# A change to a kernel

A Trainium2 kernel in raw Bass. Each change is traced through the code before it is run; then its result is given, and at the end why.

## The inputs

From the reference program:

~~~python
kernel_name = 'mk_cond_resid_d1_seqx_r4_b29770'
_drawn_inputs = setup_inputs
def setup_inputs(seed: int=0):
    np.random.seed(seed)
    _w = jnp.asarray
    def _rec_inputs():
        import jax
        import jax.numpy as jnp
        _rk = jax.random.key(seed)
        x = -0.000125 + 0.9999 * jax.random.normal(jax.random.fold_in(_rk, 1), (8, 256, 256), jnp.float32)
        _lenS = 256 - jax.random.randint(jax.random.fold_in(_rk, 7), (8,), 0, max(1, 256 // 4) + 1, jnp.int32)
        _lenS2 = 256 - jax.random.randint(jax.random.fold_in(_rk, 8), (8,), 0, max(1, 256 // 4) + 1, jnp.int32)
        cond_1024 = -0.00493535 + 1.00056 * jax.random.normal(jax.random.fold_in(_rk, 11), (8, 256), jnp.float32)
        return (x, cond_1024)
    x, cond_1024 = _rec_inputs()
    def _L0_cond_setup():
        import jax, jax.numpy as jnp
        import numpy as np
        def _lstm(x, h0, Wx, Wh, b):
            H = h0.shape[1]
            xW = jnp.einsum('ntd,dk->ntk', x, Wx) + b
            c0 = jnp.zeros_like(h0)
            def step(carry, xw_t):
                prev_h, prev_c = carry
                a = xw_t + prev_h @ Wh
                i = jax.nn.sigmoid(a[:, :H])
                f = jax.nn.sigmoid(a[:, H:2 * H])
                o = jax.nn.sigmoid(a[:, 2 * H:3 * H])
                g = jnp.tanh(a[:, 3 * H:])
                next_c = f * prev_c + i * g
                next_h = o * jnp.tanh(next_c)
                return ((next_h, next_c), next_h)
            _, hs = jax.lax.scan(step, (h0, c0), jnp.swapaxes(xW, 0, 1))
            return jnp.swapaxes(hs, 0, 1)
        key = jax.random.key(seed)
        k_x, k_h0, k_wx, k_wh = jax.random.split(key, 4)
        N, T, D, H = (64, 128, 256, 256)
        x = jax.random.normal(k_x, (N, T, D), dtype=jnp.float32)
        h0 = jax.random.normal(k_h0, (N, H), dtype=jnp.float32)
        Wx = jax.random.normal(k_wx, (D, 4 * H), dtype=jnp.float32) / jnp.sqrt(jnp.float32(D))
        Wh = jax.random.normal(k_wh, (H, 4 * H), dtype=jnp.float32) / jnp.sqrt(jnp.float32(H))
        b = jnp.zeros((4 * H,), dtype=jnp.float32)
        return {'x': x, 'h0': h0, 'Wx': Wx, 'Wh': Wh, 'b': b}
    _L0_cond_all = _L0_cond_setup()
    _L0_cond_in = {k: v for k, v in _L0_cond_all.items() if k in ('Wx', 'Wh', 'b')}
    del _L0_cond_all
    return {'x': x, 'cond_1024': cond_1024, 'L0_cond_Wx': _L0_cond_in['Wx'], 'L0_cond_Wh': _L0_cond_in['Wh'], 'L0_cond_b': _L0_cond_in['b']}
def setup_inputs(seed=0):
    import zlib
    import numpy as np
    out = dict(_drawn_inputs(seed))
    spreads = {'L0_cond_b': (0.0, 0.1)}
    factors = {'cond_1024': 4.727}
    for name, (base, spread) in spreads.items():
        noise = np.random.default_rng([zlib.crc32(name.encode()), seed]).standard_normal(out[name].shape)
        drawn = base * np.exp(spread * noise) if base else spread * noise
        out[name] = jnp.asarray(drawn.astype(out[name].dtype))
    for name, factor in factors.items():
        out[name] = (out[name] * factor).astype(out[name].dtype)
    return out
~~~

## The kernel

This version passes the check below.

~~~python
from contextlib import ExitStack
import concourse.bass as bass
from concourse import mybir
F32 = mybir.dt.float32
ALU = mybir.AluOpType
ACT = mybir.ActivationFunctionType
def lstm_residual_kernel(nc, x, cond, Wx, Wh, b, out):
    N, T, D = x.shape
    HID = cond.shape[1]
    P = 128
    U = 32
    NJ = P // U
    NC = HID // P
    NM = 4 * NC
    I, F, O, G = range(4)
    BLOCK = P // N
    NBLK = T // BLOCK
    IFG = 3 * N
    STEP = NM * N
    assert D == HID and NC == 2 and T % BLOCK == 0
    AT = {I: 0, F: N, G: 2 * N}
    PARTS = [slice(0, IFG), slice(IFG, 2 * IFG), slice(2 * IFG, STEP)]
    H0_AT, B_AT = NC * P, NC * P + NC * N
    GAIN = {I: 2.0, F: 2.0, O: 2.0, G: 4.0}
    x_blocks = x.rearrange("n (k t) d -> k t n d", t=BLOCK)
    out_blocks = out.rearrange("n (k t) d -> k t n d", t=BLOCK)
    with ExitStack() as ctx:
        def sb(name, shape, dt=F32):
            return ctx.enter_context(nc.sbuf_tensor(name, shape, dt))
        def pb(name):
            return ctx.enter_context(nc.psum_tensor(name, [P, 512], F32))
        def sem(name):
            return ctx.enter_context(nc.semaphore(name))
        wx = sb("wx", [P, NC, 4 * HID])
        wh = sb("wh", [P, NC, 4 * HID])
        b_in = sb("b_in", [NM, P])
        bias = sb("bias", [P, NM])
        ident = sb("ident", [P, P])
        x_all = sb("x_all", [P, NBLK, D])
        cond_in = sb("cond_in", [N, HID])
        xT = [sb(f"xT{i}", [P, NC, P]) for i in range(2)]
        xproj = [sb(f"xproj{i}", [P, BLOCK, STEP]) for i in range(2)]
        h0T = sb("h0T", [P, NC, N])
        hist = [sb(f"hist{i}", [P, NC, BLOCK, N]) for i in range(2)]
        gates = sb("gates", [P, 2, NC, 4 * N])
        tanh_o = sb("tanh_o", [P, NC, N])
        products = sb("products", [P, NC, 2 * N])
        tanh_c = sb("tanh_c", [P, NC, N])
        gates_ps = [[pb(f"gates_ps{k}{part}") for part in range(3)] for k in range(2)]
        proj_ps = pb("proj_ps")
        turn_ps = pb("turn_ps")
        def c_ps(t, c):
            return gates_ps[t % 2][c][:, IFG:IFG + N]
        wx_loaded = [sem(f"wx_loaded{c}") for c in range(NC)]
        wh_loaded = sem("wh_loaded")
        b_loaded = sem("b_loaded")
        cond_loaded = sem("cond_loaded")
        x_loaded = [sem(f"x_loaded{i}") for i in range(3)]
        y_stored = sem("y_stored")
        ident_set = sem("ident_set")
        c_zeroed = sem("c_zeroed")
        bias_set = sem("bias_set")
        wh_scaled = sem("wh_scaled")
        x_turned = sem("x_turned")
        xT_ready = sem("xT_ready")
        h0_ready = sem("h0_ready")
        proj_done = sem("proj_done")
        xproj_ready = sem("xproj_ready")
        ifg_done = [sem(f"ifg_done{c}") for c in range(NC)]
        o_done = sem("o_done")
        tanh_done = [sem(f"tanh_done{c}") for c in range(NC)]
        products_done = [sem(f"products_done{c}") for c in range(NC)]
        c_ready = [sem(f"c_ready{c}") for c in range(NC)]
        c_kept = sem("c_kept")
        tanh_c_done = [sem(f"tanh_c_done{c}") for c in range(NC)]
        h_ready = [sem(f"h_ready{c}") for c in range(NC)]
        h_turned = sem("h_turned")
        y_ready = sem("y_ready")
        def x_is_loaded(engine, k):
            if k < 2:
                engine.wait_ge(x_loaded[k], 16)
            else:
                engine.wait_ge(x_loaded[2], 16 * (NBLK - 2))
        def piece_at(k, s):
            i = s + 2
            return (k + 1, i // NC, i % NC) if i < BLOCK else (k + 2, (i - BLOCK) // NC, i % NC)
        block = ctx.enter_context(nc.Block())
        @block.sync
        def _(sp):
            sp.dma_start(x_all[:, 0, :], x_blocks[0]).then_inc(x_loaded[0], 16)
            sp.dma_start(cond_in[:, :], cond[:, :]).then_inc(cond_loaded, 16)
            sp.dma_start(b_in[:, :], b.rearrange("(m p) -> m p", p=P)).then_inc(b_loaded, 16)
            sp.dma_start(x_all[:, 1, :], x_blocks[1]).then_inc(x_loaded[1], 16)
            sp.dma_start(wh[:, 1, :], Wh[P:2 * P, :]).then_inc(wh_loaded, 16)
            for k in range(2, NBLK):
                sp.dma_start(x_all[:, k, :], x_blocks[k]).then_inc(x_loaded[2], 16)
            for k in range(NBLK):
                sp.wait_ge(y_ready, k + 1)
                sp.dma_start(out_blocks[k], x_all[:, k, :]).then_inc(y_stored, 16)
            sp.wait_ge(y_stored, 16 * NBLK)
        @block.gpsimd
        def _(pool):
            nc.gpsimd.memset(ident[:, :], 0.0).then_inc(ident_set, 1)
            pool.wait_ge(ident_set, 1)
            nc.gpsimd.affine_select(out=ident[:, :], in_=ident[:, :], compare_op=ALU.not_equal, fill=1.0,
                                    base=0, pattern=[[-1, P]], channel_multiplier=1).then_inc(ident_set, 1)
        @block.scalar
        def _(act):
            for c in range(NC):
                act.dma_start(wx[:, c, :], Wx[P * c:P * (c + 1), :]).then_inc(wx_loaded[c], 16)
            act.dma_start(wh[:, 0, :], Wh[0:P, :]).then_inc(wh_loaded, 16)
            for t in range(T):
                for c in range(NC):
                    act.wait_ge(ifg_done[c], t + 1)
                    nc.scalar.activation(gates[:, t % 2, c, 0:IFG], gates_ps[t % 2][c][:, 0:IFG], ACT.Tanh, scale=0.25
                                         ).then_inc(tanh_done[c], 1)
                act.wait_ge(o_done, t + 1)
                nc.scalar.activation(tanh_o[:, :, :].rearrange("p c n -> p (c n)"), gates_ps[t % 2][2][:, 0:NC * N],
                                     ACT.Tanh, scale=0.25)
                for c in range(NC):
                    act.wait_ge(c_ready[c], t + 1)
                    nc.scalar.activation(tanh_c[:, c, :], c_ps(t, c), ACT.Tanh, scale=0.5).then_inc(tanh_c_done[c], 1)
        @block.vector
        def _(dve):
            def copy_xT(k):
                dve.wait_ge(x_turned, k + 1)
                nc.vector.tensor_copy(xT[k % 2][:, :, :].rearrange("p c r -> p (c r)"), turn_ps[:, 0:NC * P]
                                      ).then_inc(xT_ready, 1)
            def copy_proj(kb, m, ps):
                q, c = divmod(m, NC)
                at = 2 * IFG + N * c if q == O else IFG * c + AT[q]
                dve.wait_ge(proj_done, NM * kb + m + 1)
                nc.vector.tensor_scalar(xproj[kb % 2][:, :, at:at + N], ps[:, 0:P].rearrange("p (t n) -> p t n", n=N),
                                        GAIN[q], bias[:, m:m + 1], ALU.mult, ALU.add).then_inc(xproj_ready, 1)
            def add_x(k):
                dve.wait_ge(h_turned, k + 1)
                nc.vector.scalar_tensor_tensor(out=x_all[:, k, :], in0=turn_ps[:, NC * P:2 * NC * P], scalar=0.5,
                                               in1=x_all[:, k, :], op0=ALU.mult, op1=ALU.add).then_inc(y_ready, 1)
            def add_up(c, to):
                return nc.vector.scalar_tensor_tensor(out=to, in0=products[:, c, N:2 * N], scalar=0.5,
                                                      in1=products[:, c, 0:N], op0=ALU.mult, op1=ALU.add)
            def step(k, s):
                t = BLOCK * k + s
                def multiply(c):
                    g = gates[:, t % 2, c, :]
                    dve.wait_ge(tanh_done[c], t + 1)
                    nc.vector.scalar_tensor_tensor(out=products[:, c, :], in0=g[:, 0:2 * N], scalar=1.0,
                                                   in1=g[:, 2 * N:4 * N], op0=ALU.add, op1=ALU.mult
                                                   ).then_inc(products_done[c], 1)
                def new_c(c):
                    dve.wait_ge(products_done[c], t + 1)
                    add_up(c, c_ps(t, c)).then_inc(c_ready[c], 1)
                def keep_c(c):
                    add_up(c, gates[:, (t + 1) % 2, c, 3 * N:4 * N]).then_inc(c_kept, 1)
                def hidden(c):
                    dve.wait_ge(tanh_c_done[c], t + 1)
                    nc.vector.scalar_tensor_tensor(out=hist[k % 2][:, c, s, :], in0=tanh_o[:, c, :], scalar=1.0,
                                                   in1=tanh_c[:, c, :], op0=ALU.add, op1=ALU.mult
                                                   ).then_inc(h_ready[c], 1)
                multiply(0)
                new_c(0)
                multiply(1)
                keep_c(0)
                new_c(1)
                hidden(0)
                keep_c(1)
                hidden(1)
            nc.vector.memset(gates[:, 0, :, 3 * N:4 * N], 0.0).then_inc(c_zeroed, 1)
            copy_xT(0)
            nc.vector.tensor_scalar(h0T[:, :, :].rearrange("p c n -> p (c n)"), turn_ps[:, H0_AT:H0_AT + NC * N],
                                    2.0, None, ALU.mult).then_inc(h0_ready, 1)
            nc.vector.tensor_scalar(bias[:, 0:NC * G], turn_ps[:, B_AT:B_AT + NC * G], GAIN[I], None, ALU.mult
                                    ).then_inc(bias_set, 1)
            nc.vector.tensor_scalar(bias[:, NC * G:NM], turn_ps[:, B_AT + NC * G:B_AT + NM], GAIN[G], None, ALU.mult
                                    ).then_inc(bias_set, 1)
            dve.wait_ge(bias_set, 2)
            first_ps = [proj_ps, *gates_ps[0], *gates_ps[1], turn_ps]
            for m in range(NM):
                copy_proj(0, m, first_ps[m])
            dve.wait_ge(wh_loaded, 16 * NC)
            nc.vector.tensor_scalar(wh[:, :, G * HID:4 * HID], wh[:, :, G * HID:4 * HID], 2.0, None, ALU.mult
                                    ).then_inc(wh_scaled, 1)
            copy_xT(1)
            copy_proj(1, 0, proj_ps)
            dve.wait_ge(c_zeroed, 1)
            for k in range(NBLK):
                for s in range(BLOCK):
                    step(k, s)
                    if s % 2 == 1:
                        kb, m, c = piece_at(k, s)
                        if kb < NBLK:
                            copy_proj(kb, m, proj_ps)
                    if s == 4 and k >= 1:
                        add_x(k - 1)
                    if s == 10 and k + 2 < NBLK:
                        copy_xT(k + 2)
            add_x(NBLK - 1)
        @block.tensor
        def _(pe):
            def turn_x(k):
                x_is_loaded(pe, k)
                for c in range(NC):
                    last = nc.tensor.transpose(turn_ps[:, P * c:P * (c + 1)], x_all[:, k, P * c:P * (c + 1)], ident[:, :])
                return last
            def turn_h(k):
                for c in range(NC):
                    last = nc.tensor.transpose(turn_ps[:, P * (NC + c):P * (NC + c + 1)],
                                               hist[k % 2][:, c, :, :].rearrange("p t n -> p (t n)"), ident[:, :])
                last.then_inc(h_turned, 1)
            def project(kb, m, c, ps):
                return nc.tensor.matmul(ps[:, 0:P], wx[:, c, P * m:P * (m + 1)], xT[kb % 2][:, c, :],
                                        start=(c == 0), stop=(c == NC - 1), skip_group_check=True)
            def inject(k, s):
                t = BLOCK * k + s
                for part, cols in enumerate(PARTS):
                    for j in range(NJ):
                        nc.tensor.matmul(gates_ps[t % 2][part][U * j:U * (j + 1), 0:cols.stop - cols.start],
                                         ident[:, U * j:U * (j + 1)], xproj[k % 2][:, s, cols],
                                         start=True, stop=False, skip_group_check=True)
            def h_before(t, c):
                if t == 0:
                    return h0T[:, c, :]
                return hist[(t - 1) // BLOCK % 2][:, c, (t - 1) % BLOCK, :]
            def recur(t, c, part, q, to, at):
                for j in range(NJ):
                    col = HID * q + P * to + U * j
                    last = nc.tensor.matmul(gates_ps[t % 2][part][U * j:U * (j + 1), at:at + N], wh[:, c, col:col + U],
                                            h_before(t, c), start=False, stop=(c == NC - 1), skip_group_check=True)
                return last
            def step(k, s):
                t = BLOCK * k + s
                pe.wait_ge(h_ready[0], t) if t else pe.wait_ge(h0_ready, 1)
                for q in (I, F, G):
                    recur(t, 0, 0, q, 0, AT[q])
                for q in (I, F):
                    recur(t, 0, 1, q, 1, AT[q])
                if t:
                    pe.wait_ge(h_ready[1], t)
                for q in (I, F, G):
                    last = recur(t, 1, 0, q, 0, AT[q])
                last.then_inc(ifg_done[0], 1)
                recur(t, 0, 1, G, 1, AT[G])
                for q in (I, F, G):
                    last = recur(t, 1, 1, q, 1, AT[q])
                last.then_inc(ifg_done[1], 1)
                for c in range(NC):
                    for to in range(NC):
                        last = recur(t, c, 2, O, to, N * to)
                last.then_inc(o_done, 1)
                if s < BLOCK - 1:
                    inject(k, s + 1)
                elif k < NBLK - 1:
                    pe.wait_ge(xproj_ready, NM * (k + 2))
                    inject(k + 1, 0)
                kb, m, c = piece_at(k, s)
                if kb < NBLK:
                    if c == 0:
                        pe.wait_ge(xT_ready, kb + 1)
                        pe.wait_ge(xproj_ready, NM * kb + m)
                    last = project(kb, m, c, proj_ps)
                    if c == NC - 1:
                        last.then_inc(proj_done, 1)
                if s == 4 and k >= 1:
                    turn_h(k - 1)
                if s == 10 and k + 2 < NBLK:
                    turn_x(k + 2).then_inc(x_turned, 1)
            def warm_up(count):
                for _ in range(count):
                    nc.tensor.matmul(gates_ps[1][2][:, 0:P], ident[:, :], ident[:, :], start=True, stop=True)
            pe.wait_ge(ident_set, 2)
            warm_up(12)
            turn_x(0)
            pe.wait_ge(cond_loaded, 16)
            for c in range(NC):
                nc.tensor.transpose(turn_ps[:, H0_AT + N * c:H0_AT + N * (c + 1)], cond_in[:, P * c:P * (c + 1)],
                                    ident[0:N, 0:N])
            pe.wait_ge(b_loaded, 16)
            nc.tensor.transpose(turn_ps[:, B_AT:B_AT + NM], b_in[:, :], ident[0:NM, 0:NM]).then_inc(x_turned, 1)
            warm_up(4)
            pe.wait_ge(xT_ready, 1)
            pe.wait_ge(bias_set, 2)
            first_ps = [proj_ps, *gates_ps[0], *gates_ps[1], turn_ps]
            for c in range(NC):
                pe.wait_ge(wx_loaded[c], 16)
                for m in range(NM):
                    last = project(0, m, c, first_ps[m])
                    if c == NC - 1:
                        last.then_inc(proj_done, 1)
            pe.wait_ge(xproj_ready, NM)
            turn_x(1).then_inc(x_turned, 1)
            inject(0, 0)
            pe.wait_ge(xT_ready, 2)
            for c in range(NC):
                last = project(1, 0, c, proj_ps)
            last.then_inc(proj_done, 1)
            pe.wait_ge(wh_scaled, 1)
            for k in range(NBLK):
                for s in range(BLOCK):
                    step(k, s)
            pe.wait_ge(h_ready[0], T)
            pe.wait_ge(h_ready[1], T)
            turn_h(NBLK - 1)
_INS = ['x', 'cond_1024', 'L0_cond_Wx', 'L0_cond_Wh', 'L0_cond_b']
_OUTS = [((8, 256, 256), 'float32')]
def kernel(**inputs):
    import numpy as _np
    import concourse.bacc as _bacc
    from concourse import mybir as _mybir
    from concourse.bass_utils import run_bass_kernel_spmd as _run
    nc = _bacc.Bacc("TRN2", target_bir_lowering=False, num_devices=1)
    arrays, args = {}, []
    for name in _INS:
        a = _np.ascontiguousarray(inputs[name])
        arrays[f"in_{name}_dram"] = a
        args.append(nc.dram_tensor(f"in_{name}_dram", a.shape, _mybir.dt.from_np(a.dtype), kind="ExternalInput").ap())
    for i, (shape, dtype) in enumerate(_OUTS):
        dt = _mybir.dt.from_np(_np.dtype(dtype))
        args.append(nc.dram_tensor(f"out_{i}_dram", shape, dt, kind="ExternalOutput").ap())
    lstm_residual_kernel(nc, *args)
    r = _run(nc, [arrays], core_ids=[0])
    got = tuple(r.results[0][f"out_{i}_dram"] for i in range(len(_OUTS)))
    return got[0]
~~~

## The check

Each version is built for the chip and then run in the instruction-level simulator with its race detector on. The run must end, and the outputs must be finite and agree with the reference within bounds. A version can fail by a data race, a semaphore race, a deadlock, NaN or inf, wrong values, a read of memory that it has not written, or a refusal by the build. The simulator fills memory that was never written with NaN and refuses most reads of bytes that still belong to an earlier tile. The race detector takes semaphore waits and drains, with what follows from them, as order. Queue order serves between TensorE's matmuls and transposes, except in the row-tile case below; on another engine it does not order a compute instruction's write after an earlier compute instruction's read, whatever the distance. It also counts as data races, when nothing orders them, two engines on one PSUM bank and 32-partition quadrant, reads included; two matmuls from different row tiles of one tiling mode into one bank and quadrant; and two Pool instructions in which different Q7 cores both read or both write the same 16 partitions, the cores being counted from each operand's start partition. A wait on an engine's compute instruction covers its earlier compute instructions. Most reads of SBUF or PSUM bytes last written under another tensor's name are refused, padding included.

## Change 1, to the kernel above

~~~diff
--- before.py
+++ after.py
@@ -13,17 +13,19 @@
     NC = HID // P
     NM = 4 * NC
     I, F, O, G = range(4)
-    BLOCK = P // N
-    NBLK = T // BLOCK
-    IFG = 3 * N
-    STEP = NM * N
-    assert D == HID and NC == 2 and T % BLOCK == 0
-    AT = {I: 0, F: N, G: 2 * N}
-    PARTS = [slice(0, IFG), slice(IFG, 2 * IFG), slice(2 * IFG, STEP)]
-    H0_AT, B_AT = NC * P, NC * P + NC * N
-    GAIN = {I: 2.0, F: 2.0, O: 2.0, G: 4.0}
-    x_blocks = x.rearrange("n (k t) d -> k t n d", t=BLOCK)
-    out_blocks = out.rearrange("n (k t) d -> k t n d", t=BLOCK)
+    BODY = 4
+    NW = T // BODY
+    W = BODY * N
+    TICK = 16 // BODY
+    RING = 4
+    STEP = 3 * 3 * N
+    assert D == HID and NC == 2 and T % (BODY * RING) == 0
+    PIECES = [(I, 0), (F, 0), (G, 0), (I, 1), (F, 1), (G, 1), (O, 0), (O, 1)]
+    THIRD = {I: 0, F: 1, G: 2}
+    x_steps = x.rearrange("n t d -> t n d")
+    out_steps = out.rearrange("n t d -> t n d")
+    def window_rows(steps, w, c):
+        return steps[BODY * w:BODY * (w + 1), :, P * c:P * (c + 1)]
     with ExitStack() as ctx:
         def sb(name, shape, dt=F32):
             return ctx.enter_context(nc.sbuf_tensor(name, shape, dt))
@@ -36,111 +38,156 @@
         b_in = sb("b_in", [NM, P])
         bias = sb("bias", [P, NM])
         ident = sb("ident", [P, P])
-        x_all = sb("x_all", [P, NBLK, D])
+        twice = sb("twice", [2 * W, 2 * W])
         cond_in = sb("cond_in", [N, HID])
-        xT = [sb(f"xT{i}", [P, NC, P]) for i in range(2)]
-        xproj = [sb(f"xproj{i}", [P, BLOCK, STEP]) for i in range(2)]
-        h0T = sb("h0T", [P, NC, N])
-        hist = [sb(f"hist{i}", [P, NC, BLOCK, N]) for i in range(2)]
+        x_first = sb("x_first", [2 * W, D])
+        x_rows = sb("x_rows", [W, D])
+        xT_first = sb("xT_first", [P, NC, 2 * W])
+        xT = sb("xT", [P, NC, W])
+        xproj = [sb(f"xproj{i}", [P, BODY, STEP]) for i in range(2)]
+        y = sb("y", [NC * W, RING, P])
+        h = sb("h", [P, NC, BODY, N])
+        hist = sb("hist", [P, NC, W])
         gates = sb("gates", [P, 2, NC, 4 * N])
         tanh_o = sb("tanh_o", [P, NC, N])
         products = sb("products", [P, NC, 2 * N])
         tanh_c = sb("tanh_c", [P, NC, N])
-        gates_ps = [[pb(f"gates_ps{k}{part}") for part in range(3)] for k in range(2)]
+        gates_ps = ctx.enter_context(nc.psum_tensor("gates_ps", [P, 2, 3, 512], F32))
         proj_ps = pb("proj_ps")
         turn_ps = pb("turn_ps")
-        def c_ps(t, c):
-            return gates_ps[t % 2][c][:, IFG:IFG + N]
+        def preact(t, part, count):
+            at = N * ((t - 1) % BODY)
+            return gates_ps[:, t % 2, part, 0:3 * W].rearrange("p (g w) -> p g w", w=W)[:, 0:count, at:at + N]
+        def turned_x():
+            return turn_ps[:, 0:NC * W]
+        def turned_h():
+            return turn_ps[0:NC * W, 2 * P:3 * P]
         wx_loaded = [sem(f"wx_loaded{c}") for c in range(NC)]
         wh_loaded = sem("wh_loaded")
         b_loaded = sem("b_loaded")
         cond_loaded = sem("cond_loaded")
-        x_loaded = [sem(f"x_loaded{i}") for i in range(3)]
-        y_stored = sem("y_stored")
+        x_first_loaded = sem("x_first_loaded")
+        x_rows_loaded = sem("x_rows_loaded")
+        y_loaded = [sem(f"y_loaded{r}") for r in range(RING)]
+        y_stored = [sem(f"y_stored{r}") for r in range(RING)]
         ident_set = sem("ident_set")
-        c_zeroed = sem("c_zeroed")
+        banks_written = sem("banks_written")
+        zeros_set = sem("zeros_set")
+        x_first_turned = sem("x_first_turned")
+        inputs_turned = sem("inputs_turned")
+        xT_first_ready = sem("xT_first_ready")
         bias_set = sem("bias_set")
+        wx_scaled = sem("wx_scaled")
         wh_scaled = sem("wh_scaled")
         x_turned = sem("x_turned")
         xT_ready = sem("xT_ready")
-        h0_ready = sem("h0_ready")
         proj_done = sem("proj_done")
         xproj_ready = sem("xproj_ready")
+        gates_seeded = sem("gates_seeded")
         ifg_done = [sem(f"ifg_done{c}") for c in range(NC)]
         o_done = sem("o_done")
         tanh_done = [sem(f"tanh_done{c}") for c in range(NC)]
         products_done = [sem(f"products_done{c}") for c in range(NC)]
         c_ready = [sem(f"c_ready{c}") for c in range(NC)]
-        c_kept = sem("c_kept")
         tanh_c_done = [sem(f"tanh_c_done{c}") for c in range(NC)]
         h_ready = [sem(f"h_ready{c}") for c in range(NC)]
+        hist_ready = sem("hist_ready")
         h_turned = sem("h_turned")
         y_ready = sem("y_ready")
-        def x_is_loaded(engine, k):
-            if k < 2:
-                engine.wait_ge(x_loaded[k], 16)
-            else:
-                engine.wait_ge(x_loaded[2], 16 * (NBLK - 2))
-        def piece_at(k, s):
-            i = s + 2
-            return (k + 1, i // NC, i % NC) if i < BLOCK else (k + 2, (i - BLOCK) // NC, i % NC)
         block = ctx.enter_context(nc.Block())
         @block.sync
         def _(sp):
-            sp.dma_start(x_all[:, 0, :], x_blocks[0]).then_inc(x_loaded[0], 16)
+            def load_rows(w):
+                w = min(w, NW - 1)
+                sp.dma_start(x_rows[:, :], x_steps[BODY * w:BODY * (w + 1)]).then_inc(x_rows_loaded, 16)
+            def load_y(w):
+                r, turn = w % RING, w // RING
+                if turn:
+                    sp.wait_ge(y_stored[r], 16 * NC * turn)
+                for c in range(NC):
+                    sp.dma_start(y[W * c:W * (c + 1), r, :], window_rows(x_steps, w, c)).then_inc(y_loaded[r], 16)
+            def store(w):
+                sp.wait_ge(y_ready, w + 1)
+                for c in range(NC):
+                    sp.dma_start(window_rows(out_steps, w, c), y[W * c:W * (c + 1), w % RING, :]
+                                 ).then_inc(y_stored[w % RING], 16)
+            sp.dma_start(x_first[:, :], x_steps[0:2 * BODY]).then_inc(x_first_loaded, 16)
+            sp.dma_start(b_in[:, :], b.rearrange("(m p) -> m p", p=P)).then_inc(b_loaded, 16)
             sp.dma_start(cond_in[:, :], cond[:, :]).then_inc(cond_loaded, 16)
-            sp.dma_start(b_in[:, :], b.rearrange("(m p) -> m p", p=P)).then_inc(b_loaded, 16)
-            sp.dma_start(x_all[:, 1, :], x_blocks[1]).then_inc(x_loaded[1], 16)
             sp.dma_start(wh[:, 1, :], Wh[P:2 * P, :]).then_inc(wh_loaded, 16)
-            for k in range(2, NBLK):
-                sp.dma_start(x_all[:, k, :], x_blocks[k]).then_inc(x_loaded[2], 16)
-            for k in range(NBLK):
-                sp.wait_ge(y_ready, k + 1)
-                sp.dma_start(out_blocks[k], x_all[:, k, :]).then_inc(y_stored, 16)
-            sp.wait_ge(y_stored, 16 * NBLK)
+            load_rows(2)
+            load_y(0)
+            for i in range(NW):
+                sp.wait_ge(x_turned, i + 1)
+                load_rows(i + 3)
+                if i > 1:
+                    store(i - 2)
+                if i + 1 < NW:
+                    load_y(i + 1)
+            store(NW - 2)
+            store(NW - 1)
+            for r in range(RING):
+                sp.wait_ge(y_stored[r], 16 * NC * (NW // RING))
         @block.gpsimd
         def _(pool):
             nc.gpsimd.memset(ident[:, :], 0.0).then_inc(ident_set, 1)
             pool.wait_ge(ident_set, 1)
             nc.gpsimd.affine_select(out=ident[:, :], in_=ident[:, :], compare_op=ALU.not_equal, fill=1.0,
                                     base=0, pattern=[[-1, P]], channel_multiplier=1).then_inc(ident_set, 1)
+            nc.gpsimd.memset(twice[:, :], 0.0).then_inc(ident_set, 1)
+            pool.wait_ge(ident_set, 3)
+            nc.gpsimd.affine_select(out=twice[:, :], in_=twice[:, :], compare_op=ALU.not_equal, fill=2.0,
+                                    base=0, pattern=[[-1, 2 * W]], channel_multiplier=1).then_inc(ident_set, 1)
         @block.scalar
         def _(act):
             for c in range(NC):
                 act.dma_start(wx[:, c, :], Wx[P * c:P * (c + 1), :]).then_inc(wx_loaded[c], 16)
             act.dma_start(wh[:, 0, :], Wh[0:P, :]).then_inc(wh_loaded, 16)
+            def seed(t):
+                if t % BODY == 0:
+                    act.wait_ge(xproj_ready, t // BODY + 1)
+                at = N * ((t - 1) % BODY)
+                nc.scalar.copy(gates_ps[:, t % 2, :, 0:3 * W].rearrange("p r (g w) -> p r g w", w=W)[:, :, :, at:at + N],
+                               xproj[t // BODY % 2][:, t % BODY, :].rearrange("p (r g n) -> p r g n", r=3, g=3)
+                               ).then_inc(gates_seeded, TICK)
+            def keep_h(w):
+                for c in range(NC):
+                    act.wait_ge(h_ready[c], TICK * (BODY * (w + 1) + 1))
+                act.wait_ge(h_turned, w + 1)
+                nc.scalar.copy(hist[:, :, :].rearrange("p c r -> p (c r)"),
+                               h[:, :, :, :].rearrange("p c t n -> p (c t n)")).then_inc(hist_ready, 16)
+            act.wait_ge(zeros_set, 4)
+            act.wait_ge(banks_written, 1)
+            seed(0)
             for t in range(T):
+                seed(t + 1)
+                if t and t % BODY == 0:
+                    keep_h(t // BODY - 1)
                 for c in range(NC):
                     act.wait_ge(ifg_done[c], t + 1)
-                    nc.scalar.activation(gates[:, t % 2, c, 0:IFG], gates_ps[t % 2][c][:, 0:IFG], ACT.Tanh, scale=0.25
-                                         ).then_inc(tanh_done[c], 1)
+                    nc.scalar.activation(gates[:, t % 2, c, 0:3 * N].rearrange("p (g n) -> p g n", n=N), preact(t, c, 3),
+                                         ACT.Tanh, scale=0.25).then_inc(tanh_done[c], 1)
                 act.wait_ge(o_done, t + 1)
-                nc.scalar.activation(tanh_o[:, :, :].rearrange("p c n -> p (c n)"), gates_ps[t % 2][2][:, 0:NC * N],
-                                     ACT.Tanh, scale=0.25)
+                nc.scalar.activation(tanh_o[:, :, :], preact(t, 2, NC), ACT.Tanh, scale=0.25)
                 for c in range(NC):
                     act.wait_ge(c_ready[c], t + 1)
-                    nc.scalar.activation(tanh_c[:, c, :], c_ps(t, c), ACT.Tanh, scale=0.5).then_inc(tanh_c_done[c], 1)
+                    nc.scalar.activation(tanh_c[:, c, :], gates[:, (t + 1) % 2, c, 3 * N:4 * N], ACT.Tanh, scale=0.5
+                                         ).then_inc(tanh_c_done[c], 1)
+            keep_h(NW - 1)
         @block.vector
         def _(dve):
-            def copy_xT(k):
-                dve.wait_ge(x_turned, k + 1)
-                nc.vector.tensor_copy(xT[k % 2][:, :, :].rearrange("p c r -> p (c r)"), turn_ps[:, 0:NC * P]
-                                      ).then_inc(xT_ready, 1)
-            def copy_proj(kb, m, ps):
-                q, c = divmod(m, NC)
-                at = 2 * IFG + N * c if q == O else IFG * c + AT[q]
-                dve.wait_ge(proj_done, NM * kb + m + 1)
-                nc.vector.tensor_scalar(xproj[kb % 2][:, :, at:at + N], ps[:, 0:P].rearrange("p (t n) -> p t n", n=N),
-                                        GAIN[q], bias[:, m:m + 1], ALU.mult, ALU.add).then_inc(xproj_ready, 1)
-            def add_x(k):
-                dve.wait_ge(h_turned, k + 1)
-                nc.vector.scalar_tensor_tensor(out=x_all[:, k, :], in0=turn_ps[:, NC * P:2 * NC * P], scalar=0.5,
-                                               in1=x_all[:, k, :], op0=ALU.mult, op1=ALU.add).then_inc(y_ready, 1)
-            def add_up(c, to):
-                return nc.vector.scalar_tensor_tensor(out=to, in0=products[:, c, N:2 * N], scalar=0.5,
-                                                      in1=products[:, c, 0:N], op0=ALU.mult, op1=ALU.add)
-            def step(k, s):
-                t = BLOCK * k + s
+            def copy_proj(w, ps, width, at):
+                nc.vector.tensor_tensor(xproj[w % 2][:, :, 0:NM * N].rearrange("p t (m n) -> p m t n", n=N),
+                                        ps[:, 0:NM * width].rearrange("p (m w) -> p m w", w=width)[:, :, at:at + W]
+                                        .rearrange("p m (t n) -> p m t n", n=N),
+                                        bias[:, :].unsqueeze(2).unsqueeze(3).to_broadcast([P, NM, BODY, N]), ALU.add
+                                        ).then_inc(xproj_ready, 1)
+            def add_x(w):
+                dve.wait_ge(h_turned, w + 2)
+                dve.wait_ge(y_loaded[w % RING], 16 * NC * (w // RING + 1))
+                nc.vector.scalar_tensor_tensor(out=y[:, w % RING, :], in0=turned_h(), scalar=0.5, in1=y[:, w % RING, :],
+                                               op0=ALU.mult, op1=ALU.add).then_inc(y_ready, 1)
+            def step(t):
                 def multiply(c):
                     g = gates[:, t % 2, c, :]
                     dve.wait_ge(tanh_done[c], t + 1)
@@ -149,157 +196,153 @@
                                                    ).then_inc(products_done[c], 1)
                 def new_c(c):
                     dve.wait_ge(products_done[c], t + 1)
-                    add_up(c, c_ps(t, c)).then_inc(c_ready[c], 1)
-                def keep_c(c):
-                    add_up(c, gates[:, (t + 1) % 2, c, 3 * N:4 * N]).then_inc(c_kept, 1)
+                    nc.vector.scalar_tensor_tensor(out=gates[:, (t + 1) % 2, c, 3 * N:4 * N], in0=products[:, c, N:2 * N],
+                                                   scalar=0.5, in1=products[:, c, 0:N], op0=ALU.mult, op1=ALU.add
+                                                   ).then_inc(c_ready[c], 1)
                 def hidden(c):
                     dve.wait_ge(tanh_c_done[c], t + 1)
-                    nc.vector.scalar_tensor_tensor(out=hist[k % 2][:, c, s, :], in0=tanh_o[:, c, :], scalar=1.0,
+                    nc.vector.scalar_tensor_tensor(out=h[:, c, t % BODY, :], in0=tanh_o[:, c, :], scalar=1.0,
                                                    in1=tanh_c[:, c, :], op0=ALU.add, op1=ALU.mult
-                                                   ).then_inc(h_ready[c], 1)
+                                                   ).then_inc(h_ready[c], TICK)
                 multiply(0)
                 new_c(0)
                 multiply(1)
-                keep_c(0)
                 new_c(1)
                 hidden(0)
-                keep_c(1)
                 hidden(1)
-            nc.vector.memset(gates[:, 0, :, 3 * N:4 * N], 0.0).then_inc(c_zeroed, 1)
-            copy_xT(0)
-            nc.vector.tensor_scalar(h0T[:, :, :].rearrange("p c n -> p (c n)"), turn_ps[:, H0_AT:H0_AT + NC * N],
-                                    2.0, None, ALU.mult).then_inc(h0_ready, 1)
-            nc.vector.tensor_scalar(bias[:, 0:NC * G], turn_ps[:, B_AT:B_AT + NC * G], GAIN[I], None, ALU.mult
-                                    ).then_inc(bias_set, 1)
-            nc.vector.tensor_scalar(bias[:, NC * G:NM], turn_ps[:, B_AT + NC * G:B_AT + NM], GAIN[G], None, ALU.mult
-                                    ).then_inc(bias_set, 1)
-            dve.wait_ge(bias_set, 2)
-            first_ps = [proj_ps, *gates_ps[0], *gates_ps[1], turn_ps]
-            for m in range(NM):
-                copy_proj(0, m, first_ps[m])
+            nc.vector.memset(gates[:, 0, :, 3 * N:4 * N], 0.0).then_inc(zeros_set, 1)
+            nc.vector.memset(h[:, :, 0:BODY - 1, :], 0.0).then_inc(zeros_set, 1)
+            nc.vector.memset(hist[:, :, :], 0.0).then_inc(hist_ready, 16)
+            for tile in xproj:
+                nc.vector.memset(tile[:, :, NM * N:STEP], 0.0).then_inc(zeros_set, 1)
+            dve.wait_ge(x_first_turned, 1)
+            nc.vector.tensor_copy(xT_first[:, :, :].rearrange("p c r -> p (c r)"), proj_ps[:, 0:NC * 2 * W]
+                                  ).then_inc(xT_first_ready, 1)
+            for c in range(NC):
+                dve.wait_ge(wx_loaded[c], 16)
+                nc.vector.tensor_scalar(wx[:, c, G * HID:4 * HID], wx[:, c, G * HID:4 * HID], 2.0, None, ALU.mult
+                                        ).then_inc(wx_scaled, 1)
+            dve.wait_ge(inputs_turned, 1)
+            for m, (q, c) in enumerate(PIECES):
+                at = NC * N + NC * q + c
+                nc.vector.tensor_scalar(bias[:, m:m + 1], turn_ps[:, at:at + 1], 4.0 if q == G else 2.0, None, ALU.mult
+                                        ).then_inc(bias_set, 1)
+            for c in range(NC):
+                nc.vector.tensor_scalar(h[:, c, BODY - 1, :], turn_ps[:, N * c:N * (c + 1)], 2.0, None, ALU.mult
+                                        ).then_inc(h_ready[c], TICK)
             dve.wait_ge(wh_loaded, 16 * NC)
             nc.vector.tensor_scalar(wh[:, :, G * HID:4 * HID], wh[:, :, G * HID:4 * HID], 2.0, None, ALU.mult
                                     ).then_inc(wh_scaled, 1)
-            copy_xT(1)
-            copy_proj(1, 0, proj_ps)
-            dve.wait_ge(c_zeroed, 1)
-            for k in range(NBLK):
-                for s in range(BLOCK):
-                    step(k, s)
-                    if s % 2 == 1:
-                        kb, m, c = piece_at(k, s)
-                        if kb < NBLK:
-                            copy_proj(kb, m, proj_ps)
-                    if s == 4 and k >= 1:
-                        add_x(k - 1)
-                    if s == 10 and k + 2 < NBLK:
-                        copy_xT(k + 2)
-            add_x(NBLK - 1)
+            dve.wait_ge(bias_set, NM)
+            dve.wait_ge(proj_done, 1)
+            for w in range(2):
+                copy_proj(w, proj_ps, 2 * W, W * w)
+            dve.wait_ge(zeros_set, 4)
+            for i in range(NW):
+                for s in range(BODY):
+                    step(BODY * i + s)
+                    if s == 0:
+                        dve.wait_ge(x_turned, i + 1)
+                        nc.vector.tensor_copy(xT[:, :, :].rearrange("p c r -> p (c r)"), turned_x()).then_inc(xT_ready, 16)
+                    if s == 2 and i:
+                        add_x(i - 1)
+                    if s == 3:
+                        dve.wait_ge(proj_done, i + 2)
+                        copy_proj(i + 2, proj_ps, W, 0)
+            add_x(NW - 1)
         @block.tensor
         def _(pe):
-            def turn_x(k):
-                x_is_loaded(pe, k)
-                for c in range(NC):
-                    last = nc.tensor.transpose(turn_ps[:, P * c:P * (c + 1)], x_all[:, k, P * c:P * (c + 1)], ident[:, :])
+            def turn_h():
+                for c in range(NC):
+                    last = nc.tensor.matmul(turned_h()[W * c:W * (c + 1), :], hist[:, c, :], ident[:, :],
+                                            start=True, stop=True, skip_group_check=True)
+                last.then_inc(h_turned, 1)
+            def turn_x():
+                for c in range(NC):
+                    for j in range(NJ):
+                        last = nc.tensor.matmul(turned_x()[U * j:U * (j + 1), W * c:W * (c + 1)],
+                                                x_rows[:, P * c + U * j:P * c + U * (j + 1)], twice[0:W, 0:W],
+                                                start=True, stop=True, skip_group_check=True)
+                last.then_inc(x_turned, 1)
+            def recur(s, c, part, q, to, third, j0=0, j1=NJ):
+                for j in range(j0, j1):
+                    col = HID * q + P * to + U * j
+                    last = nc.tensor.matmul(gates_ps[U * j:U * (j + 1), s % 2, part, W * third:W * (third + 1)],
+                                            wh[:, c, col:col + U], h[:, c, :, :].rearrange("p t n -> p (t n)"),
+                                            start=False, stop=(c == NC - 1), skip_group_check=True)
                 return last
-            def turn_h(k):
-                for c in range(NC):
-                    last = nc.tensor.transpose(turn_ps[:, P * (NC + c):P * (NC + c + 1)],
-                                               hist[k % 2][:, c, :, :].rearrange("p t n -> p (t n)"), ident[:, :])
-                last.then_inc(h_turned, 1)
-            def project(kb, m, c, ps):
-                return nc.tensor.matmul(ps[:, 0:P], wx[:, c, P * m:P * (m + 1)], xT[kb % 2][:, c, :],
-                                        start=(c == 0), stop=(c == NC - 1), skip_group_check=True)
-            def inject(k, s):
-                t = BLOCK * k + s
-                for part, cols in enumerate(PARTS):
+            def project(m, moving, width):
+                q, to = PIECES[m]
+                for c in range(NC):
                     for j in range(NJ):
-                        nc.tensor.matmul(gates_ps[t % 2][part][U * j:U * (j + 1), 0:cols.stop - cols.start],
-                                         ident[:, U * j:U * (j + 1)], xproj[k % 2][:, s, cols],
-                                         start=True, stop=False, skip_group_check=True)
-            def h_before(t, c):
-                if t == 0:
-                    return h0T[:, c, :]
-                return hist[(t - 1) // BLOCK % 2][:, c, (t - 1) % BLOCK, :]
-            def recur(t, c, part, q, to, at):
-                for j in range(NJ):
-                    col = HID * q + P * to + U * j
-                    last = nc.tensor.matmul(gates_ps[t % 2][part][U * j:U * (j + 1), at:at + N], wh[:, c, col:col + U],
-                                            h_before(t, c), start=False, stop=(c == NC - 1), skip_group_check=True)
+                        col = HID * q + P * to + U * j
+                        last = nc.tensor.matmul(proj_ps[U * j:U * (j + 1), width * m:width * (m + 1)], wx[:, c, col:col + U],
+                                                moving[:, c, :], start=(c == 0), stop=(c == NC - 1), skip_group_check=True)
                 return last
-            def step(k, s):
-                t = BLOCK * k + s
-                pe.wait_ge(h_ready[0], t) if t else pe.wait_ge(h0_ready, 1)
+            def step(tick, s):
+                now = tick + TICK * (s + 1)
+                pe.wait_ge(h_ready[0], now)
                 for q in (I, F, G):
-                    recur(t, 0, 0, q, 0, AT[q])
-                for q in (I, F):
-                    recur(t, 0, 1, q, 1, AT[q])
-                if t:
-                    pe.wait_ge(h_ready[1], t)
+                    recur(s, 0, 0, q, 0, THIRD[q])
+                recur(s, 0, 1, I, 1, THIRD[I])
+                recur(s, 0, 1, F, 1, THIRD[F], 0, NJ // 2)
+                pe.wait_ge(h_ready[1], now)
                 for q in (I, F, G):
-                    last = recur(t, 1, 0, q, 0, AT[q])
+                    last = recur(s, 1, 0, q, 0, THIRD[q])
                 last.then_inc(ifg_done[0], 1)
-                recur(t, 0, 1, G, 1, AT[G])
+                recur(s, 0, 1, F, 1, THIRD[F], NJ // 2, NJ)
+                recur(s, 0, 1, G, 1, THIRD[G])
                 for q in (I, F, G):
-                    last = recur(t, 1, 1, q, 1, AT[q])
+                    last = recur(s, 1, 1, q, 1, THIRD[q])
                 last.then_inc(ifg_done[1], 1)
                 for c in range(NC):
                     for to in range(NC):
-                        last = recur(t, c, 2, O, to, N * to)
+                        last = recur(s, c, 2, O, to, to)
                 last.then_inc(o_done, 1)
-                if s < BLOCK - 1:
-                    inject(k, s + 1)
-                elif k < NBLK - 1:
-                    pe.wait_ge(xproj_ready, NM * (k + 2))
-                    inject(k + 1, 0)
-                kb, m, c = piece_at(k, s)
-                if kb < NBLK:
-                    if c == 0:
-                        pe.wait_ge(xT_ready, kb + 1)
-                        pe.wait_ge(xproj_ready, NM * kb + m)
-                    last = project(kb, m, c, proj_ps)
-                    if c == NC - 1:
-                        last.then_inc(proj_done, 1)
-                if s == 4 and k >= 1:
-                    turn_h(k - 1)
-                if s == 10 and k + 2 < NBLK:
-                    turn_x(k + 2).then_inc(x_turned, 1)
-            def warm_up(count):
-                for _ in range(count):
-                    nc.tensor.matmul(gates_ps[1][2][:, 0:P], ident[:, :], ident[:, :], start=True, stop=True)
+            def warm_up(bank):
+                return nc.tensor.matmul(bank[:, 0:P], ident[:, :], ident[:, :], start=True, stop=True)
             pe.wait_ge(ident_set, 2)
-            warm_up(12)
-            turn_x(0)
+            for i in range(10):
+                warm_up(gates_ps[:, 0, i % 3, :])
+            pe.wait_ge(ident_set, 4)
+            pe.wait_ge(x_first_loaded, 16)
+            for c in range(NC):
+                last = nc.tensor.matmul(proj_ps[:, 2 * W * c:2 * W * (c + 1)], x_first[:, P * c:P * (c + 1)], twice[:, :],
+                                        start=True, stop=True, skip_group_check=True)
+            last.then_inc(x_first_turned, 1)
             pe.wait_ge(cond_loaded, 16)
             for c in range(NC):
-                nc.tensor.transpose(turn_ps[:, H0_AT + N * c:H0_AT + N * (c + 1)], cond_in[:, P * c:P * (c + 1)],
-                                    ident[0:N, 0:N])
+                nc.tensor.transpose(turn_ps[:, N * c:N * (c + 1)], cond_in[:, P * c:P * (c + 1)], ident[0:N, 0:N])
             pe.wait_ge(b_loaded, 16)
-            nc.tensor.transpose(turn_ps[:, B_AT:B_AT + NM], b_in[:, :], ident[0:NM, 0:NM]).then_inc(x_turned, 1)
-            warm_up(4)
-            pe.wait_ge(xT_ready, 1)
-            pe.wait_ge(bias_set, 2)
-            first_ps = [proj_ps, *gates_ps[0], *gates_ps[1], turn_ps]
-            for c in range(NC):
-                pe.wait_ge(wx_loaded[c], 16)
-                for m in range(NM):
-                    last = project(0, m, c, first_ps[m])
-                    if c == NC - 1:
-                        last.then_inc(proj_done, 1)
-            pe.wait_ge(xproj_ready, NM)
-            turn_x(1).then_inc(x_turned, 1)
-            inject(0, 0)
-            pe.wait_ge(xT_ready, 2)
-            for c in range(NC):
-                last = project(1, 0, c, proj_ps)
+            nc.tensor.transpose(turn_ps[:, N * NC:N * NC + NM], b_in[:, :], ident[0:NM, 0:NM]
+                                ).then_inc(inputs_turned, 1)
+            for i in range(6):
+                last = warm_up(gates_ps[:, i // 3, i % 3, :])
+            last.then_inc(banks_written, 1)
+            pe.wait_ge(xT_first_ready, 1)
+            pe.wait_ge(wx_scaled, NC)
+            for m in range(NM):
+                last = project(m, xT_first, 2 * W)
             last.then_inc(proj_done, 1)
             pe.wait_ge(wh_scaled, 1)
-            for k in range(NBLK):
-                for s in range(BLOCK):
-                    step(k, s)
-            pe.wait_ge(h_ready[0], T)
-            pe.wait_ge(h_ready[1], T)
-            turn_h(NBLK - 1)
+            pe.wait_ge(gates_seeded, TICK)
+            with pe.Fori(0, 16 * NW, 16) as tick:
+                for s in range(BODY):
+                    step(tick, s)
+                    pe.wait_ge(gates_seeded, tick + TICK * (s + 2))
+                    if s == 0:
+                        pe.wait_ge(hist_ready, tick + 16)
+                        pe.wait_ge(x_rows_loaded, tick + 16)
+                        turn_h()
+                        turn_x()
+                    if s == 1:
+                        pe.wait_ge(xT_ready, tick + 16)
+                    for m in ((), (0, 1, 2), (3, 4, 5), (6, 7))[s]:
+                        last = project(m, xT, W)
+                    if s == BODY - 1:
+                        last.then_inc(proj_done, 1)
+            pe.wait_ge(hist_ready, 16 * (NW + 1))
+            turn_h()
 _INS = ['x', 'cond_1024', 'L0_cond_Wx', 'L0_cond_Wh', 'L0_cond_b']
 _OUTS = [((8, 256, 256), 'float32')]
 def kernel(**inputs):
~~~

### Trace

1. The diff in order.
   - Constants: BODY=4, NW=64, W=32, TICK=4, RING=4, STEP=72, with PIECES and THIRD.
   - Buffers: `twice`, `x_first`, `x_rows`, `xT_first`, `xT`, `y`, `h`, one `hist`, and `gates_ps` as one six-bank tensor. With `proj_ps` and `turn_ps` that makes 8 banks.
   - Semaphores renamed or added: `gates_seeded`, `hist_ready`, `banks_written`, `zeros_set`, the `y_*` rings.
   - Sync: ring loads and stores. Pool: `twice`.
   - ACT: `seed` and `keep_h`. DVE: `c` kept only in `gates`, `h` in four slots, a new projection copy.
   - PE: a `Fori` loop whose `recur` writes 32 columns, with `inject` gone.

2. Columns. `recur` multiplies all four slots of `h` into 32 columns. h(t-1) lies in slot (t-1)%4, and `preact` reads `at = N*((t-1)%BODY)`. For t=0 this is slot 3, where DVE puts 2*h0; slots 0..2 come from the memset `h[:, :, 0:BODY - 1, :]`. For t=5 it is slot 0, bank set 1. The other columns gather finite junk and are never read: bank set 0 seeds only slots 3 and 1, set 1 only 0 and 2. The junk grows at most linearly over 128 additions.

3. Do the written bits make `start=False` add onto the seed? The six warm-ups `warm_up(gates_ps[:, i // 3, i % 3, :])` write columns 0:128 of every bank, and 3W=96 lies inside. No later `start=True` touches those banks. The Trainium skill's PSUM page says that ScalarE writes leave the bits alone and that a matmul adds where the bit is set. So the seed survives.

4. Seeding order. `seed(t+1)` writes bank set (t+1)%2 at ACT iteration t. PE last used that set in step t-1, and ACT passed `o_done >= t`. PE step t is in the other three banks. ACT's read `preact(t-1)` was at slot (t-2)%4 while the seed writes slot t%4, so the bytes differ. The same slot was read at t-3, and ACT has since waited on `c_ready` of later steps, which DVE raises only after `tanh_c_done`. PE waits `tick + TICK*(s+2)` = 4(t+2), the count after seed(t+1). The last is seed(256): it needs `xproj_ready` 65, and the copies reach 66.

5. Is `h` overwritten under PE? `hidden(t)` waits `tanh_c_done`, which ACT raises after `o_done >= t+1`, so every `recur` of step t is complete. PE waits `now` = 16i+4(s+1) = 4(t+1); `h_ready` is 4 at the start and 4(t+2) after step t. It matches at t=0 (4), t=129 (520) and t=255 (1024).

6. `keep_h(w)` runs at t=4(w+1) and waits 4(4(w+1)+1), exactly the count after step 4w+3. DVE's next write to slot 0 waits for that step's `tanh_c_done`, later on ACT than the copy. `hist` is freed by `h_turned >= w+1`. Window i waits `hist_ready` 16(i+1): i=0 takes the memset, i=1 keep_h(0). Two engines increment this semaphore, so could ACT's +16 meet the first wait? keep_h(0) needs `h_turned >= 1`, which comes only after PE passed 16. That order is forced.

7. Is there a bank conflict in `turn_ps`? In the loop PE writes it only at s=0: `turn_h`, then `turn_x`. DVE reads the x part after `x_turned >= i+1`, and the h part at s=2. The next `turn_h` waits for keep_h(i), hence for `h_ready` of step 4i+3, which DVE raises after both reads. The prologue's reads precede `h_ready` 4 as well, except none lie after it that touch a bank PE writes then. `turn_x` uses only row tile 0; `turn_h` is K=128, another mode. Order holds.

8. `proj_ps`. Windows project at s=1..3 after `xT_ready` 16(i+1), which DVE raises after copy_proj(i+1). `start=(c == 0)` clears a bank quadrant, yet each m finishes its c=1 right after, and older data stay. The initial width is 8*64=512 columns, one bank. `proj_done` is 1, then i+2, equal to `dve.wait_ge(proj_done, i + 2)`. copy_proj(i+2) overwrites `xproj[i%2]` after `tanh_c_done` of step 4i+3, behind all seeds of window i. Columns 64:72 are memset under `zeros_set`, total 4.

9. Scales. `twice` makes xT = 2x; wx and wh have G doubled, and bias holds 2b or 4b. Bias columns follow PIECES through `NC * N + NC * q + c`, and b sits at 16..23. m maps to r=m//3, g=m%3, so part 0 is I,F,G of chunk 0 and part 2 is O,O, as `recur` and `preact(t, 2, NC)` use them. The value before tanh is 0.25 times 2 or 4. Arithmetic agrees.

10. `c`. `new_c` writes `gates[(t+1)%2]`; ACT reads it after `c_ready`, and DVE's next `multiply` waits `tanh_done[c] >= t+2`, raised after that. The earlier reader of those bytes, multiply at t-1, is covered by `products_done` and the ACT read by `tanh_c_done`. `tanh_o` and `tanh_c` are rewritten after `ifg_done`, which implies both `h_ready`.

11. DMA. x_rows: load 2, then i+3 after `x_turned` i+1, one in flight. PE waits 16(i+1). y: two DMAs make 32 per turn, and the next turn waits `y_stored[r]` 32*turn. Stores run 0..61, 62, 63, ending at 512 each. add_x(w) waits `h_turned` w+2, the last 65, and PE raises 65. No cycle: load_rows(i+3) precedes store(i-2), whose `y_ready` i-1 was raised in window i-1. The last row load has no reader, and it conflicts with nothing.

12. Pool: `ident_set` reaches 2 by the first select, then 3 and 4; a wait on a later instruction covers the earlier. Both tiles start at partition 0, so the same cores serve them. All instructions keep at most three free dimensions: the seed is 3x3x8, copy_proj 8x4x8. GpSimd has no PSUM operand, and `add_x` and `copy_proj` have one PSUM input each. Compute increments of 4 and 16 differ from the customary 1; the Trainium skill's overview says compute semaphores go by 1, and whether the builder objects is not shown. The register-valued waits of `Fori` are likewise an open point.

13. Weighing. No data fault was found. The riskiest access is ACT's seed beneath PE accumulation; it is closed by `pe.wait_ge(gates_seeded, tick + TICK * (s + 2))` and by ACT's `o_done` wait. The remaining doubt is the builder's view of the larger increments and of the PE loop. The forecast is a pass.

Verdict before the run: it passes the check (chance of passing: 82 in 100).

### Result

The version failed with a semaphore race.

~~~text
SemaphoreRace: The program ends on core 0 but no engine of the core is ordered after these semaphore increments. Wait for each on core 0 before the program ends (a plain Pool drain also waits for Pool's own DMAs):
  semaphore $106 x_rows_loaded: SP (I-555) (incremented it to 1040)
~~~

## Trying a fix

The message names an increment of `x_rows_loaded` to 1040, made by SP, that no engine is ordered after when the program ends. SP calls `load_rows(2)` once and `load_rows(i + 3)` for each of NW = 64 values of i, so 65 loads add 16 * 65 = 1040. PE's wait, `pe.wait_ge(x_rows_loaded, tick + 16)`, ends at 1008 + 16 = 1024. The change's unconditional load at i = 63 is therefore waited for by nobody. Step 11 saw that it has no reader but took that as harmless. A repair must wait for that load or omit it; omitting it fits, because its bytes are unused. The other DMA counts close: each `y_loaded` and `y_stored` ends at 512 and is waited for there, and the single loads have waits.

~~~diff
--- before.py
+++ after.py
@@ -120,5 +120,6 @@
             for i in range(NW):
                 sp.wait_ge(x_turned, i + 1)
-                load_rows(i + 3)
+                if i + 1 < NW:
+                    load_rows(i + 3)
                 if i > 1:
                     store(i - 2)
~~~

With the guard, 64 row loads bring `x_rows_loaded` to 1024, the value PE waits for in its last window, so no increment is left over. Windows 0 to 63 still get their rows, and the order of the stores and of the `y` loads is unchanged. No buffer or wait is added. What remains is a second fault hidden behind the end-of-program report; the recounted DMA totals make that unlikely. Chance of passing: 93 in 100.

The patched version passed the check.

The run confirms that the surplus row load was the fault and that no second one showed behind it; the patched version was not run on a chip. The guard cures the fault by removing the transfer, which nothing reads, and takes back nothing else of the change. The other place to mend was SP's tail: a wait there for `x_rows_loaded` at `16 * (NW + 1)` would keep the load and cover it.

## Why change 1 failed

The rule behind the message is that some engine must be ordered after each DMA's increment before the program ends. A wait for a later DMA does not in general serve for an earlier one. The Trainium skill's DMA page says that completion is not FIFO per issuing engine. Before the change, PE waited for the full count of the later loads, `16 * (NBLK - 2)`.

On a chip. No instruction reads the extra load's data, so this run's output would likely be right (not run).

The trace in hindsight. Step 11 held the fault and let it go: "The last row load has no reader, and it conflicts with nothing." It looked only for a conflict over bytes. It assumed that a DMA without a reader needs no wait.

The step recorded "PE waits 16(i+1)" but never compared its last value with the number of calls to `load_rows`. It did make that comparison for `y_stored` (512 each), and step 4 matched `seed(256)` to a count.

Step 13's doubts about larger increments and the `Fori` loop did not matter: the patched version keeps both and passes. Step 7's sentence on the prologue reads is muddled. DVE makes them before it raises `wh_scaled`, for which PE waits before the loop.

To carry over. When a loop prefetches a DMA ahead of its consumer with a clamped index, compare the semaphore's total increments with the largest value any engine waits for. A surplus last load needs some engine ordered after its increment before the program ends, as by a wait (for one of Pool's own DMAs a plain Pool drain also serves), even if nothing reads it, or should not be issued.
